# A change to a kernel

A Trainium2 kernel in raw Bass. Each change is traced through the code before it is run; then its result is given, and at the end why.

## The kernel

This version passes the check below. Parts that the changes do not touch are left out, as marked.

~~~python
import concourse.bass as bass
from concourse import mybir
from contextlib import ExitStack
F32 = mybir.dt.float32
F32R = mybir.dt.float32r
ALU = mybir.AluOpType
ACT = mybir.ActivationFunctionType
AX = mybir.AxisListType
P = 128
EPS = 1e-6
ZROW = 48
TENSOR_STEPS = ["cond_T", "bias_T", "mod_T", "qkv_bias", "gate_rows", "proj_bias", "mlp_bias"]
SCALAR_STEPS = ["exp_cond", "wqkv_hi", "wp_hi", "w1_hi", "w2_hi"]
VECTOR_STEPS = ["plus_one", "recip", "silu", "bias_T", "mod_msa", "mod_mlp", "scale_msa", "scale_mlp",
                "wqkv_lo", "qkv_bias", "gate_rows", "proj_bias", "gate_proj_bias", "gate_mlp_bias",
                "wp_lo", "mlp_bias"]
POOL_STEPS = ["minus_half", "eps", "ident_zero", "ident", "v_zero0", "v_zero1", "v_one0", "v_one1", "q_stack0", "k_stack0",
              "q_stack1", "k_stack1", "zero_rows", "w1_lo", "w2_lo"]
def done(steps, name):
    return steps.index(name) + 1
def adaln_block_kernel(nc, x, cond, w_qkv, b_qkv, w_proj, b_proj, w_ada, b_ada, w1, b1, w2, b2, out):
    B, T, C = x.shape
    F = w1.shape[1]
    H = 16
    D = C // H
    SCALE = float(D) ** -0.5
    KC = C // P
    NT = T // P
    FT = F // P
    HG = 4
    NCH = (H // HG) * NT
    NMX = (H // 2) * NT
    NF1 = FT // 2
    assert D == 16 and KC == 2 and NT == 2 and B % 2 == 0 and B >= 4
    R_ADA, R_QKV, R_B1 = 0, 6 * KC, 9 * KC
    NROW = R_B1 + FT
    SHIFT1, SCALE1, SHIFT2, SCALE2 = 0, KC, 3 * KC, 4 * KC
    qk_scr = nc.dram_tensor("qk_scratch", [4, C, T], F32, kind="Internal").ap()
    gate_scr = nc.dram_tensor("gate_scratch", [B, 4 * C], F32, kind="Internal").ap()
    max_scr = nc.dram_tensor("max_scratch", [2, 2, H, T], F32, kind="Internal").ap()
    ctx = ExitStack()
    with ctx:
        def sb(name, shape, dt=F32):
            return ctx.enter_context(nc.sbuf_tensor(name, shape, dt))
        def sem(name):
            return ctx.enter_context(nc.semaphore(name))
# ... lines 47 to 52 left out
        w2_hi = sb("w2_hi", [P, FT, C], F32R)
        w2_lo = sb("w2_lo", [P, FT, C], F32R)
# ... lines 55 to 59 left out
        g_hi = sb("g_hi", [P, FT, T], F32R)
        g_lo = sb("g_lo", [P, FT, T], F32R)
        x_in = sb("x_in", [P, NT, C])
        x_res = sb("x_res", [P, NT, C])
        x2 = sb("x2", [P, NT, C])
        prod = sb("prod", [P, NT, C])
        xn1 = sb("xn1", [P, NT, C])
        xn2 = sb("xn2", [P, NT, C])
        h1_hi = sb("h1_hi", [P, KC, T], F32R)
        h1_lo = sb("h1_lo", [P, KC, T], F32R)
        h2_hi = sb("h2_hi", [P, KC, T], F32R)
# ... lines 71 to 77 left out
        gates = sb("gates", [P, 4, C])
# ... lines 79 to 84 left out
        mv1 = sb("mv1", [P, NT, 2])
        mv2 = sb("mv2", [P, NT, 2])
        ve1 = sb("ve1", [P, NT])
        ve2 = sb("ve2", [P, NT])
        rstd1 = sb("rstd1", [P, NT])
        rstd2 = sb("rstd2", [P, NT])
        eps = sb("eps", [P, NT])
        minus_half = sb("minus_half", [P, NT])
        ident = sb("ident", [P, P])
# ... lines 94 to 105 left out
        w1_raw = probs_flat[:, 0:KC * F].rearrange("p (k n) -> p k n", k=KC)
        wqkv_raw = gelu_flat[:, 0:KC * 3 * C].rearrange("p (k n) -> p k n", k=KC)
        w2_raw = gelu_flat[:, 0:FT * C].rearrange("p (k n) -> p k n", k=FT)
        cond_sb = xn2[0:B, 0, :]
        bias_rows = xn2[0:NROW, 1, 0:P]
        rows = o_raw[0:B, :, :]
        row_bias = gates[0:B, :, :]
        ps = ctx.enter_context(nc.psum_tensor("ps", [P, 8, 512], F32))
        def halves(bank):
            return ps[:, bank, :].rearrange("p (a n) -> p a n", a=2)
        s_cond, s_bias, s_wada, s_wqkv, s_wp, s_rowb, s_w1, s_w2 = (
            sem(n) for n in ("s_cond", "s_bias", "s_wada", "s_wqkv", "s_wp", "s_rowb", "s_w1", "s_w2"))
        s_xin, s_xres, s_gates, s_gscr, s_qkscr, s_stack, s_mrow, s_mscr, s_zscr, s_out = (
            sem(n) for n in ("s_xin", "s_xres", "s_gates", "s_gscr", "s_qkscr", "s_stack", "s_mrow", "s_mscr", "s_zscr", "s_out"))
        t_set, a_set, v_set, p_set = (sem(n) for n in ("t_set", "a_set", "v_set", "p_set"))
        t_h1, t_qk, t_v, t_smax, t_m, t_st, t_pv, t_ot, t_ot2, t_proj, t_h2, t_f1, t_f2 = (
            sem(n) for n in ("t_h1", "t_qk", "t_v", "t_smax", "t_m", "t_st", "t_pv", "t_ot", "t_ot2",
                             "t_proj", "t_h2", "t_f1", "t_f2"))
        a_h1, a_qk, a_v, a_m, a_exp, a_oraw, a_oT, a_h2, a_gelu = (
            sem(n) for n in ("a_h1", "a_qk", "a_v", "a_m", "a_exp", "a_oraw", "a_oT", "a_h2", "a_gelu"))
        v_bn1, v_mv1, v_xn1, v_h1, v_qk, v_m, v_max, v_oraw, v_rec, v_otok, v_oT = (
            sem(n) for n in ("v_bn1", "v_mv1", "v_xn1", "v_h1", "v_qk", "v_m", "v_max", "v_oraw",
                             "v_rec", "v_otok", "v_oT"))
        v_prod, v_x2, v_bn2, v_mv2, v_xn2, v_h2, v_ghi, v_y = (
            sem(n) for n in ("v_prod", "v_x2", "v_bn2", "v_mv2", "v_xn2", "v_h2", "v_ghi", "v_y"))
        p_ve1, p_rstd1, p_ve2, p_rstd2, p_xres, p_x2g, p_glo, p_y = (
            sem(n) for n in ("p_ve1", "p_rstd1", "p_ve2", "p_rstd2", "p_xres", "p_x2g", "p_glo", "p_y"))
        DX = 16
        N_STACK = 7 * DX
        N_SCR = 4 * DX
        x_b = x.rearrange("b (t p) c -> b p t c", p=P)
        out_b = out.rearrange("b (t p) c -> b p t c", p=P)
        HEAD_START = {
            "sp": [(s_out, DX)],
            "pe": [(t_ot, 1), (t_ot2, 1), (t_proj, 1), (t_h2, 1), (t_f1, NF1), (t_f2, NT)],
            "act": [(a_gelu, FT)],
            "dve": [(v_ghi, NF1), (v_y, NT)],
            "pool": [(p_x2g, 1), (p_glo, NF1), (p_y, NT)],
        }
        def head_start(name, engine):
            for s, n in HEAD_START[name]:
                engine.sem_inc(s, n)
        block = ctx.enter_context(nc.Block())
        def batches(engine, step):
            with engine.Fori(0, (B - 2) // 2) as pair:
                step(pair * 2, 0, 2)
                step(pair * 2 + 1, 1, 2)
            step(B - 2, 0, 1)
            step(B - 1, 1, 0)
        @block.sync
        def _(sp):
            head_start("sp", sp)
            def of(dram, b):
                return dram[b] if isinstance(b, int) else dram[bass.ds(b, 1)].rearrange("a p t c -> (a p) t c")
            def load_x(b):
                if not (isinstance(b, int) and b == 0):
                    sp.wait_ge(v_xn1, b * NT)
                sp.dma_start(x_in[:, :, :], of(x_b, b)).then_inc(s_xin, DX)
            def stack(b, par):
                if isinstance(b, int) and b == 0:
                    sp.wait_ge(p_set, done(POOL_STEPS, "k_stack0"))
                    sp.wait_ge(p_set, done(POOL_STEPS, "zero_rows"))
                    for r in range(2):
                        sp.dma_start(max_scr[1, r], zero_rows[:, :]).then_inc(s_zscr, DX)
                    sp.wait_ge(s_zscr, 2 * DX)
                elif isinstance(b, int) and b == 1:
                    sp.wait_ge(p_set, done(POOL_STEPS, "k_stack1"))
                if not (isinstance(b, int) and b == 0):
                    sp.wait_ge(s_stack, b * N_STACK)
                sp.wait_ge(a_qk, b * 4 + 4)
                sp.wait_ge(v_qk, b * 4 + 4)
                for n, t in enumerate((qk_hi, qk_lo)):
                    for m in range(2):
                        sp.dma_start(qk_scr[2 * m + n].rearrange("(k p) t -> p k t", p=P),
                                     t[:, KC * m:KC * (m + 1), :].bitcast(F32)).then_inc(s_qkscr, DX)
                if not (isinstance(b, int) and b < 2):
                    sp.wait_ge(t_st, (b - 1) * NCH)
                sp.dma_start(q_stack[par][ZROW:ZROW + 2, :, :].bitcast(F32), max_scr[1]).then_inc(s_stack, DX)
                sp.wait_ge(s_qkscr, b * N_SCR + N_SCR)
                for dst, pieces in ((q_stack[par], (0, 1, 0)), (k_stack[par], (2, 2, 3))):
                    for r, piece in enumerate(pieces):
                        sp.dma_start(dst[D * r:D * (r + 1), :, :].bitcast(F32),
                                     qk_scr[piece].rearrange("(h d) t -> d h t", d=D)).then_inc(s_stack, DX)
            def max_rows(b, par):
                sp.wait_ge(a_m, b + 1)
                sp.wait_ge(v_m, b + 1)
                for r, t in enumerate((m_hi, m_lo)):
                    sp.dma_start(max_scr[0, r], t[:, :].bitcast(F32)).then_inc(s_mscr, DX)
                sp.wait_ge(s_mscr, b * 2 * DX + 2 * DX)
                sp.dma_start(q_stack[par][ZROW:ZROW + 2, :, :].bitcast(F32), max_scr[0]).then_inc(s_mrow, DX)
            sp.dma_start(cond_sb, cond).then_inc(s_cond, DX)
            for r0, v in ((R_ADA, b_ada), (R_QKV, b_qkv), (R_B1, b1)):
                n = v.shape[0] // P
                sp.dma_start(bias_rows[r0:r0 + n, :], v.rearrange("(r p) -> r p", p=P)).then_inc(s_bias, DX)
            load_x(0)
            sp.dma_start(wada_raw, w_ada.rearrange("(k p) n -> p k n", p=P)).then_inc(s_wada, DX)
# ... lines 202 to 214 left out
            sp.wait_ge(v_set, done(VECTOR_STEPS, "gate_mlp_bias"))
            sp.dma_start(gate_scr, rows.rearrange("b s c -> b (s c)")).then_inc(s_gscr, DX)
            sp.wait_ge(s_gscr, DX)
            max_rows(0, 0)
            def step(b, par, ahead):
                if ahead == 2:
                    load_x(b + 2)
                sp.wait_ge(p_y, b * NT + NT)
                gate_b = gate_scr[bass.ds(b, 1), :] if not isinstance(b, int) else gate_scr[b:b + 1, :]
                sp.dma_start(gates[:, :, :].rearrange("p s c -> p (s c)"),
                             gate_b.broadcast_to([P, 4 * C])).then_inc(s_gates, DX)
                sp.dma_start(x_res[:, :, :], of(x_b, b)).then_inc(s_xres, DX)
                if ahead == 2:
                    stack(b + 2, par)
                if ahead >= 1:
                    max_rows(b + 1, 1 - par)
                sp.wait_ge(p_y, b * NT + (NT + NT))
                sp.dma_start(of(out_b, b), x2[:, :, :]).then_inc(s_out, DX)
            batches(sp, step)
            sp.wait_ge(s_out, B * DX + DX)
        @block.tensor
        def _(pe):
            head_start("pe", pe)
            def three(out_ap, a_hi, a_lo, b_hi, b_lo, first, last):
                pe.matmul(out_ap, a_hi, b_hi, start=first, stop=False)
                pe.matmul(out_ap, a_hi, b_lo, start=False, stop=False)
                return pe.matmul(out_ap, a_lo, b_hi, start=False, stop=last)
            def norm_T(b):
                pe.wait_ge(v_xn1, b * NT + NT)
                for k in range(KC):
                    for t in range(NT):
                        last = pe.transpose(halves(0)[:, k, P * t:P * (t + 1)],
                                            xn1[:, t, P * k:P * (k + 1)], ident[:, :])
                last.then_inc(t_h1, 1)
            def qk_tiles(b, m, bank):
                pe.wait_ge(a_h1, b * KC + KC)
                pe.wait_ge(v_h1, b * KC + KC)
                for j in range(KC):
                    c = C * m + P * j
                    for k in range(KC):
                        last = three(halves(bank)[:, j, :], wqkv_hi[:, k, c:c + P], wqkv_lo[:, k, c:c + P],
                                     h1_hi[:, k, :], h1_lo[:, k, :], k == 0, k == KC - 1)
                last.then_inc(t_qk, 1)
            def v_tiles(b):
                for t in range(NT):
                    for k in range(KC):
                        tt = slice(P * t, P * (t + 1))
                        last = three(halves(2)[:, t, :], h1_hi[:, k, tt], h1_lo[:, k, tt],
                                     wqkv_hi[:, k, 2 * C:3 * C], wqkv_lo[:, k, 2 * C:3 * C],
                                     k == 0, k == KC - 1)
                last.then_inc(t_v, 1)
            def max_scores(b, par, s):
                t, hp = s // (H // 2), s % (H // 2)
                if s == 0:
                    pe.wait_ge(s_stack, b * N_STACK + N_STACK)
                if s >= 2:
                    pe.wait_ge(v_max, b * NMX + (s - 1))
                for u in range(2):
                    h = 2 * hp + u
                    last = pe.matmul(halves(4 + s % 2)[:, u, :], q_stack[par][:, h, P * t:P * (t + 1)],
                                     k_stack[par][:, h, :], start=True, stop=True)
                last.then_inc(t_smax, 1)
            def max_T(b):
                pe.wait_ge(v_max, b * NMX + NMX)
                for t in range(NT):
                    last = pe.transpose(ps[0:H, 5, P * t:P * (t + 1)], neg_max[:, t, :], ident[:, :])
                last.then_inc(t_m, 1)
            def scores(b, par, c):
                g, t = c // NT, c % NT
                if c >= 2:
                    pe.wait_ge(a_exp, b * NCH + (c - 1))
                for u in range(HG):
                    h = HG * g + u
                    last = pe.matmul(halves(2 * (c % 2) + u // 2)[:, u % 2, :],
                                     k_stack[par][:, h, P * t:P * (t + 1)], q_stack[par][:, h, :],
                                     start=True, stop=True)
                last.then_inc(t_st, 1)
            def p_v(b, par, c):
                g, t = c // NT, c % NT
                pe.wait_ge(a_exp, b * NCH + (c + 1))
                if c == 0:
                    pe.wait_ge(v_y, b * NT + NT)
                for u in range(HG):
                    last = pe.matmul(halves(6 + g // 2)[32 * u:32 * (u + 1), g % 2, :],
                                     v_ext[par][:, t, HG * g + u, :],
                                     probs[:, c % 4, T * u:T * (u + 1)],
                                     start=(t == 0), stop=(t == NT - 1))
                last.then_inc(t_pv, 1)
            pe.wait_ge(p_set, done(POOL_STEPS, "ident"))
            pe.wait_ge(s_cond, DX)
            for k in range(KC):
                last = pe.transpose(ps[:, 7, B * k:B * (k + 1)], cond_sb[:, P * k:P * (k + 1)], ident[0:B, 0:B])
            last.then_inc(t_set, 1)
            pe.wait_ge(s_bias, 3 * DX)
            pe.transpose(ps[:, 6, 0:NROW], bias_rows, ident[0:NROW, 0:NROW]).then_inc(t_set, 1)
            pe.wait_ge(v_set, done(VECTOR_STEPS, "silu"))
            pe.wait_ge(s_wada, DX)
# ... lines 312 to 358 left out
            pe.wait_ge(v_qk, 8)
            pe.wait_ge(a_set, done(SCALAR_STEPS, "w2_hi"))
            pe.wait_ge(p_set, done(POOL_STEPS, "w2_lo"))
            pe.wait_ge(v_set, done(VECTOR_STEPS, "mlp_bias"))
            pe.wait_ge(a_m, 1)
            pe.wait_ge(v_m, 1)
            def step(b, par, ahead):
                pe.wait_ge(s_mrow, b * DX + DX)
                pe.wait_ge(a_gelu, b * FT + FT)
                pe.wait_ge(a_v, b + 2 if ahead else b + 1)
                for c in range(NCH):
                    scores(b, par, c)
# ... lines 371 to 404 left out
                    v_tiles(b + 2)
                if ahead:
                    max_T(b + 1)
                pe.wait_ge(v_xn2, b * NT + NT)
                for k in range(KC):
                    for t in range(NT):
                        last = pe.transpose(halves(3)[:, k, P * t:P * (t + 1)], xn2[:, t, P * k:P * (k + 1)],
                                            ident[:, :])
                last.then_inc(t_h2, 1)
                if ahead == 2:
                    pe.wait_ge(a_qk, b * 4 + 12)
                    pe.wait_ge(v_qk, b * 4 + 12)
                if ahead:
                    pe.wait_ge(a_m, b + 2)
                    pe.wait_ge(v_m, b + 2)
                pe.wait_ge(a_h2, b * KC + KC)
                pe.wait_ge(v_h2, b * KC + KC)
                for f in range(FT):
                    for k in range(KC):
                        ff = slice(P * f, P * (f + 1))
                        last = three(halves((0, 1, 4, 5)[f // 2])[:, f % 2, :], w1_hi[:, k, ff],
                                     w1_lo[:, k, ff], h2_hi[:, k, :], h2_lo[:, k, :], k == 0, k == KC - 1)
                    if f % 2:
                        last.then_inc(t_f1, 1)
                for f in range(FT):
                    if f % 2 == 0:
                        pe.wait_ge(v_ghi, b * NF1 + (NF1 + f // 2 + 1))
                        pe.wait_ge(p_glo, b * NF1 + (NF1 + f // 2 + 1))
                    for t in range(NT):
                        tt = slice(P * t, P * (t + 1))
                        last = three(ps[:, 6 + t, 0:C], g_hi[:, f, tt], g_lo[:, f, tt],
                                     w2_hi[:, f, :], w2_lo[:, f, :], f == 0, f == FT - 1)
                        if f == FT - 1:
                            last.then_inc(t_f2, 1)
            batches(pe, step)
        @block.scalar
        def _(act):
            head_start("act", act)
            def of(b):
                return bass.ds(b, 1) if not isinstance(b, int) else slice(b, b + 1)
            def h1_part(b):
                act.wait_ge(t_h1, b + 1)
                if not (isinstance(b, int) and b == 0):
                    act.wait_ge(t_v, b)
                for k in range(KC):
                    act.activation(h1_hi[:, k, :], halves(0)[:, k, :], ACT.Copy,
                                   scale=mod_T[:, SCALE1 + k, of(b)]).then_inc(a_h1, 1)
            def qk_part(b, m):
                if m == 0 and not (isinstance(b, int) and b == 0):
                    act.wait_ge(s_qkscr, b * N_SCR)
                act.wait_ge(t_qk, b * 2 + (m + 1))
                for j in range(KC):
                    act.activation(qk_hi[:, KC * m + j, :], halves(1 - m)[:, j, :], ACT.Identity,
                                   bias=qkv_bias[:, KC * m + j, of(b)]).then_inc(a_qk, 1)
            def v_part(b, par):
                act.wait_ge(t_v, b + 1)
                act.activation(v_ext[par][:, :, :, 0:D],
                               halves(2).rearrange("p t (h d) -> p t h d", d=D), ACT.Copy).then_inc(a_v, 1)
            def m_part(b):
                act.wait_ge(t_m, b + 1)
                if not (isinstance(b, int) and b == 0):
                    act.wait_ge(s_mscr, b * 2 * DX)
                act.activation(m_hi[:, :], ps[0:H, 5, 0:T], ACT.Copy).then_inc(a_m, 1)
            act.wait_ge(t_set, done(TENSOR_STEPS, "cond_T"))
            act.activation(exp_c[:, :, :], ps[:, 7, 0:KC * B].rearrange("p (k b) -> p k b", k=KC), ACT.Exp,
# ... lines 470 to 487 left out
            act.wait_ge(s_w2, DX)
            act.activation(w2_hi[:, :, :], w2_raw, ACT.Copy).then_inc(a_set, 1)
            m_part(0)
            act.wait_ge(v_set, done(VECTOR_STEPS, "mlp_bias"))
            act.wait_ge(p_set, done(POOL_STEPS, "w2_lo"))
            act.wait_ge(t_set, done(TENSOR_STEPS, "mlp_bias"))
            def step(b, par, ahead):
                for c in range(NCH):
                    act.wait_ge(t_st, b * NCH + (c + 1))
                    if c >= 4:
                        act.wait_ge(t_pv, b * NCH + (c - 3))
                    act.activation(probs[:, c % 4, :], ps[:, 2 * (c % 2):2 * (c % 2) + 2, :]
                                   .rearrange("p a n -> p (a n)"), ACT.Exp, scale=SCALE).then_inc(a_exp, 1)
                act.wait_ge(t_pv, b * NCH + NCH // 2)
                act.wait_ge(t_ot, b + 1)
                act.activation(o_raw[:, 0:2, :], halves(6), ACT.Copy).then_inc(a_oraw, 1)
                if ahead == 2:
                    h1_part(b + 2)
                    qk_part(b + 2, 0)
                act.wait_ge(t_ot2, b + 2)
                act.wait_ge(t_proj, b + 1)
                act.activation(oT_hi[:, :, :], halves(6), ACT.Copy).then_inc(a_oT, 1)
                if ahead == 2:
                    qk_part(b + 2, 1)
                    v_part(b + 2, par)
                if ahead:
                    m_part(b + 1)
                act.wait_ge(t_h2, b + 2)
                act.wait_ge(t_f1, b * NF1 + NF1)
                for k in range(KC):
                    act.activation(h2_hi[:, k, :], halves(3)[:, k, :], ACT.Copy,
                                   scale=mod_T[:, SCALE2 + k, of(b)]).then_inc(a_h2, 1)
                act.wait_ge(v_ghi, b * NF1 + NF1)
                act.wait_ge(p_glo, b * NF1 + NF1)
                for f in range(FT):
                    if f % 2 == 0:
                        act.wait_ge(t_f1, b * NF1 + (NF1 + f // 2 + 1))
                    act.activation(gelu[:, f, :], halves((0, 1, 4, 5)[f // 2])[:, f % 2, :],
                                   ACT.Gelu_apprx_tanh, bias=mlp_bias[:, f, of(b)]).then_inc(a_gelu, 1)
            batches(act, step)
        @block.vector
        def _(dve):
            head_start("dve", dve)
            def of(b):
                return bass.ds(b, 1) if not isinstance(b, int) else slice(b, b + 1)
            def norm_stats(src, b, stats, mv, s_bn, s_mv, between):
                for t in range(NT):
                    dve.bn_stats(stats[:, t, :], src[:, t, :]).then_inc(s_bn, 1)
                dve.wait_ge(s_bn, b * NT + NT)
                between()
                for t in range(NT):
                    dve.bn_aggr(mv[:, t, :], stats[:, t, :]).then_inc(s_mv, 1)
            def norm_apply(src, b, mv, rstd, dst, s_rstd, s_xn):
                dve.wait_ge(s_rstd, b + 1)
                for t in range(NT):
                    dve.tensor_scalar(dst[:, t, :], src[:, t, :], mv[:, t, 0:1], rstd[:, t:t + 1],
                                      ALU.subtract, ALU.mult).then_inc(s_xn, 1)
            def norm1_stats(b, between=lambda: None):
                dve.wait_ge(s_xin, b * DX + DX)
                norm_stats(x_in, b, stats1, mv1, v_bn1, v_mv1, between)
            def norm1_apply(b):
                if not (isinstance(b, int) and b == 0):
                    dve.wait_ge(t_h1, b)
                norm_apply(x_in, b, mv1, rstd1, xn1, p_rstd1, v_xn1)
            def h1_part(b):
                if not (isinstance(b, int) and b == 0):
                    dve.wait_ge(t_v, b)
                dve.wait_ge(a_h1, b * KC + KC)
                for k in range(KC):
                    dve.scalar_tensor_tensor(h1_lo[:, k, :], halves(0)[:, k, :], mod_T[:, SCALE1 + k, of(b)],
                                             h1_hi[:, k, :].bitcast(F32), ALU.mult, ALU.subtract
                                             ).then_inc(v_h1, 1)
            def qk_part(b, m):
                if m == 0 and not (isinstance(b, int) and b == 0):
                    dve.wait_ge(s_qkscr, b * N_SCR)
                dve.wait_ge(a_qk, b * 4 + (KC * m + KC))
                for j in range(KC):
                    n = KC * m + j
                    dve.scalar_tensor_tensor(qk_lo[:, n, :], halves(1 - m)[:, j, :], qkv_bias[:, n, of(b)],
                                             qk_hi[:, n, :].bitcast(F32), ALU.add, ALU.subtract
                                             ).then_inc(v_qk, 1)
            def reduce_max(b, s):
                t, hp = s // (H // 2), s % (H // 2)
                if s == 0 and not (isinstance(b, int) and b == 0):
                    dve.wait_ge(t_m, b)
                dve.wait_ge(t_smax, b * NMX + (s + 1))
                dve.tensor_reduce(neg_max[:, t, 2 * hp:2 * hp + 2], halves(4 + s % 2), AX.X, ALU.max,
                                  negate=True).then_inc(v_max, 1)
            def m_part(b):
                dve.wait_ge(a_m, b + 1)
                if not (isinstance(b, int) and b == 0):
                    dve.wait_ge(s_mscr, b * 2 * DX)
                dve.tensor_tensor(m_lo[:, :], ps[0:H, 5, 0:T], m_hi[:, :].bitcast(F32), ALU.subtract
                                  ).then_inc(v_m, 1)
            def wide(ap2, n):
                return ap2.unsqueeze(2).broadcast_to([ap2.shape[0], ap2.shape[1], n])
            dve.wait_ge(a_set, done(SCALAR_STEPS, "exp_cond"))
            dve.tensor_scalar(exp_c[:, :, :], exp_c[:, :, :], 1.0, None, ALU.add).then_inc(v_set, 1)
            dve.wait_ge(v_set, done(VECTOR_STEPS, "plus_one"))
            dve.reciprocal(cond_T[:, :, :], exp_c[:, :, :]).then_inc(v_set, 1)
            dve.wait_ge(v_set, done(VECTOR_STEPS, "recip"))
            dve.tensor_tensor(silu_T[:, :, :], ps[:, 7, 0:KC * B].rearrange("p (k b) -> p k b", k=KC),
                              cond_T[:, :, :], ALU.mult).then_inc(v_set, 1)
            dve.wait_ge(t_set, done(TENSOR_STEPS, "bias_T"))
            dve.tensor_copy(bias_T[:, :], ps[:, 6, 0:NROW]).then_inc(v_set, 1)
            norm1_stats(0)
            norm1_apply(0)
            dve.wait_ge(v_set, done(VECTOR_STEPS, "bias_T"))
            dve.wait_ge(t_set, done(TENSOR_STEPS, "mod_T"))
            for m0 in (SHIFT1, SHIFT2):
                dve.tensor_tensor(mod_T[:, m0:m0 + 2 * KC, :],
                                  ps[:, 4, B * m0:B * (m0 + 2 * KC)].rearrange("p (m b) -> p m b", b=B),
                                  wide(bias_T[:, m0:m0 + 2 * KC], B), ALU.add).then_inc(v_set, 1)
            dve.wait_ge(v_set, done(VECTOR_STEPS, "mod_mlp"))
            for m0 in (SCALE1, SCALE2):
# ... lines 603 to 610 left out
            dve.tensor_tensor(qkv_bias[:, :, :], ps[:, 3, 0:3 * KC * B].rearrange("p (m b) -> p m b", b=B),
                              wide(bias_T[:, R_QKV:R_QKV + 3 * KC], B), ALU.add).then_inc(v_set, 1)
            norm1_stats(1)
            norm1_apply(1)
# ... lines 615 to 619 left out
            qk_part(1, 1)
            dve.wait_ge(s_rowb, 4 * DX)
            dve.wait_ge(t_set, done(TENSOR_STEPS, "gate_rows"))
            dve.tensor_tensor(rows[:, 0:2, :], halves(5)[0:B], row_bias[:, 0:2, :], ALU.add
                              ).then_inc(v_set, 1)
            dve.wait_ge(t_set, done(TENSOR_STEPS, "proj_bias"))
            dve.tensor_tensor(rows[:, 2, :], ps[0:B, 6, 0:C], row_bias[:, 2, :], ALU.add
                              ).then_inc(v_set, 1)
            dve.wait_ge(v_set, done(VECTOR_STEPS, "proj_bias"))
            dve.tensor_tensor(rows[:, 2, :], rows[:, 2, :], rows[:, 0, :], ALU.mult).then_inc(v_set, 1)
            dve.tensor_tensor(rows[:, 3, :], row_bias[:, 3, :], rows[:, 1, :], ALU.mult).then_inc(v_set, 1)
            dve.wait_ge(a_set, done(SCALAR_STEPS, "wp_hi"))
            dve.tensor_tensor(wp_lo[:, :, :], wp_raw, wp_hi[:, :, :].bitcast(F32), ALU.subtract
                              ).then_inc(v_set, 1)
# ... lines 634 to 636 left out
            dve.tensor_tensor(mlp_bias[:, :, :], ps[:, 7, 0:FT * B].rearrange("p (m b) -> p m b", b=B),
                              wide(bias_T[:, R_B1:R_B1 + FT], B), ALU.add).then_inc(v_set, 1)
            m_part(0)
            dve.wait_ge(s_gscr, DX)
            def gate(n):
                return gates[:, n:n + 1, :].broadcast_to([P, NT, C])
            def step(b, par, ahead):
                if ahead:
                    for s in range(NMX):
                        if ahead == 2 and s == NMX // 2:
                            norm1_stats(b + 2, lambda: reduce_max(b + 1, s))
                        else:
                            reduce_max(b + 1, s)
                        if ahead == 2 and s == NMX // 2 + 2:
                            norm1_apply(b + 2)
                dve.wait_ge(t_pv, b * NCH + NCH)
                dve.wait_ge(t_ot, b + 1)
                dve.tensor_copy(o_raw[:, 2:4, :], halves(7)).then_inc(v_oraw, 1)
                if ahead == 2:
                    h1_part(b + 2)
                dve.wait_ge(t_ot, b + 2)
                o_ps = ps[:, 2:4, :].rearrange("p t (h e) -> p (t h) e", e=32)
                dve.reciprocal(den_rec[:, :], o_ps[:, :, D]).then_inc(v_rec, 1)
                dve.wait_ge(v_rec, b + 1)
                dve.wait_ge(t_ot2, b + 1)
                dve.tensor_tensor(o_tok[:, :, :].rearrange("p t (h d) -> p (t h) d", d=D), o_ps[:, :, 0:D],
                                  wide(den_rec[:, :], D), ALU.mult).then_inc(v_otok, 1)
                if ahead == 2:
                    qk_part(b + 2, 0)
                dve.wait_ge(a_oT, b + 1)
                dve.wait_ge(t_proj, b + 1)
                dve.tensor_tensor(oT_lo[:, :, :], halves(6), oT_hi[:, :, :].bitcast(F32), ALU.subtract
                                  ).then_inc(v_oT, 1)
                if ahead == 2:
                    qk_part(b + 2, 1)
                dve.wait_ge(t_proj, b + 2)
                dve.wait_ge(s_gates, b * DX + DX)
                dve.wait_ge(p_y, b * NT + NT)
                dve.tensor_tensor(prod[:, :, :], halves(7), gate(0), ALU.mult).then_inc(v_prod, 1)
                dve.wait_ge(v_prod, b + 1)
                dve.wait_ge(p_xres, b + 1)
                dve.wait_ge(s_out, b * DX + DX)
                dve.tensor_tensor(x2[:, :, :], prod[:, :, :], x_res[:, :, :], ALU.add).then_inc(v_x2, 1)
                dve.wait_ge(v_x2, b + 1)
                norm_stats(x2, b, stats2, mv2, v_bn2, v_mv2, (lambda: m_part(b + 1)) if ahead else lambda: None)
                dve.wait_ge(t_h2, b + 1)
                norm_apply(x2, b, mv2, rstd2, xn2, p_rstd2, v_xn2)
                dve.wait_ge(a_h2, b * KC + KC)
                for k in range(KC):
                    dve.scalar_tensor_tensor(h2_lo[:, k, :], halves(3)[:, k, :], mod_T[:, SCALE2 + k, of(b)],
                                             h2_hi[:, k, :].bitcast(F32), ALU.mult, ALU.subtract
                                             ).then_inc(v_h2, 1)
                dve.wait_ge(t_f2, b * NT + NT)
                for j in range(NF1):
                    dve.wait_ge(a_gelu, b * FT + (FT + 2 * j + 2))
                    dve.tensor_copy(g_hi[:, 2 * j:2 * j + 2, :], gelu[:, 2 * j:2 * j + 2, :]).then_inc(v_ghi, 1)
                for t in range(NT):
                    dve.wait_ge(t_f2, b * NT + (NT + t + 1))
                    dve.tensor_tensor(prod[:, t, :], ps[:, 6 + t, 0:C], gates[:, 1, :], ALU.mult
                                      ).then_inc(v_y, 1)
            batches(dve, step)
        @block.gpsimd
        def _(pool):
            head_start("pool", pool)
            def rstd_of(b, mv, ve, rstd, s_mv, s_ve, s_rstd):
                pool.wait_ge(s_mv, b * NT + NT)
                pool.tensor_tensor(ve[:, :], mv[:, :, 1], eps[:, :], ALU.add).then_inc(s_ve, 1)
                pool.wait_ge(s_ve, b + 1)
                pool.tensor_tensor(rstd[:, :], ve[:, :], minus_half[:, :], ALU.pow).then_inc(s_rstd, 1)
            def rstd1_of(b):
                rstd_of(b, mv1, ve1, rstd1, v_mv1, p_ve1, p_rstd1)
            pool.memset(minus_half[:, :], -0.5).then_inc(p_set, 1)
            pool.memset(eps[:, :], EPS).then_inc(p_set, 1)
            pool.memset(ident[:, :], 0.0).then_inc(p_set, 1)
            pool.wait_ge(p_set, done(POOL_STEPS, "ident_zero"))
            pool.affine_select(out=ident[:, :], in_=ident[:, :], compare_op=ALU.not_equal, fill=1.0, base=0,
                               pattern=[[-1, P]], channel_multiplier=1).then_inc(p_set, 1)
            rstd1_of(0)
            for i in range(2):
                pool.memset(v_ext[i][:, :, :, D:32], 0.0).then_inc(p_set, 1)
            pool.wait_ge(p_set, done(POOL_STEPS, "v_zero1"))
            for i in range(2):
                pool.memset(v_ext[i][:, :, :, D:D + 1], 1.0).then_inc(p_set, 1)
            for i in range(2):
                pool.memset(q_stack[i][:, :, :].bitcast(F32), 0.0).then_inc(p_set, 1)
                pool.memset(k_stack[i][:, :, :].bitcast(F32), 1.0).then_inc(p_set, 1)
                if i == 0:
                    rstd1_of(1)
            pool.memset(zero_rows[:, :], 0.0).then_inc(p_set, 1)
            pool.wait_ge(a_set, done(SCALAR_STEPS, "w1_hi"))
            pool.tensor_tensor(w1_lo[:, :, :], w1_raw, w1_hi[:, :, :].bitcast(F32), ALU.subtract
                               ).then_inc(p_set, 1)
            pool.wait_ge(a_set, done(SCALAR_STEPS, "w2_hi"))
            pool.tensor_tensor(w2_lo[:, :, :], w2_raw, w2_hi[:, :, :].bitcast(F32), ALU.subtract
                               ).then_inc(p_set, 1)
            def step(b, par, ahead):
                pool.wait_ge(s_gates, b * DX + DX)
                pool.wait_ge(s_xres, b * DX + DX)
                pool.tensor_tensor(x_res[:, :, :], x_res[:, :, :], gates[:, 2:3, :].broadcast_to([P, NT, C]),
                                   ALU.add).then_inc(p_xres, 1)
                if ahead == 2:
                    rstd1_of(b + 2)
                rstd_of(b, mv2, ve2, rstd2, v_mv2, p_ve2, p_rstd2)
                pool.tensor_tensor(x_res[:, :, :], x2[:, :, :], gates[:, 3:4, :].broadcast_to([P, NT, C]),
                                   ALU.add).then_inc(p_x2g, 1)
                for j in range(NF1):
                    jj = slice(2 * j, 2 * j + 2)
                    pool.wait_ge(v_ghi, b * NF1 + (NF1 + j + 1))
                    if j == 0:
                        pool.wait_ge(t_f2, b * NT + NT)
                    pool.tensor_tensor(g_lo[:, jj, :], gelu[:, jj, :], g_hi[:, jj, :].bitcast(F32),
                                       ALU.subtract).then_inc(p_glo, 1)
                pool.wait_ge(v_xn2, b * NT + NT)
                pool.wait_ge(p_x2g, b + 2)
                for t in range(NT):
                    pool.wait_ge(v_y, b * NT + (NT + t + 1))
                    pool.tensor_tensor(x2[:, t, :], prod[:, t, :], x_res[:, t, :], ALU.add).then_inc(p_y, 1)
            batches(pool, step)
_INS = ['x', 'cond_1024', 'L0_cond_w_qkv', 'L0_cond_b_qkv', 'L0_cond_w_proj', 'L0_cond_b_proj',
        'L0_cond_w_ada', 'L0_cond_b_ada', 'L0_cond_w1', 'L0_cond_b1', 'L0_cond_w2', 'L0_cond_b2']
def kernel(**inputs):
    import numpy as _np
    import concourse.bacc as _bacc
    from concourse import mybir as _mybir
    from concourse.bass_utils import run_bass_kernel_spmd as _run
    nc = _bacc.Bacc("TRN2", target_bir_lowering=False, num_devices=1)
    arrays, args = {}, []
    for name in _INS:
        a = _np.ascontiguousarray(inputs[name])
        arrays[f"in_{name}_dram"] = a
        args.append(nc.dram_tensor(f"in_{name}_dram", a.shape, _mybir.dt.from_np(a.dtype), kind="ExternalInput").ap())
    shape = inputs['x'].shape
    args.append(nc.dram_tensor("out_0_dram", shape, _mybir.dt.from_np(_np.dtype('float32')), kind="ExternalOutput").ap())
    adaln_block_kernel(nc, *args)
    r = _run(nc, [arrays], core_ids=[0])
    return r.results[0]["out_0_dram"]
~~~

## The check

Each version is built for the chip and then run in the instruction-level simulator with its race detector on. The run must end, and the outputs must be finite and agree with the reference within bounds. A version can fail by a data race, a semaphore race, a deadlock, NaN or inf, wrong values, a read of memory that it has not written, or a refusal by the build. The simulator fills memory that was never written with NaN and refuses most reads of bytes that still belong to an earlier tile. The race detector takes semaphore waits and drains, with what follows from them, as order. Queue order serves between TensorE's matmuls and transposes, except in the row-tile case below; on another engine it does not order a compute instruction's write after an earlier compute instruction's read, whatever the distance. It also counts as data races, when nothing orders them, two engines on one PSUM bank and 32-partition quadrant, reads included; two matmuls from different row tiles of one tiling mode into one bank and quadrant; and two Pool instructions in which different Q7 cores both read or both write the same 16 partitions, the cores being counted from each operand's start partition. A wait on an engine's compute instruction covers its earlier compute instructions. Most reads of SBUF or PSUM bytes last written under another tensor's name are refused, padding included.

## Change 1, to the kernel above

~~~diff
--- before.py
+++ after.py
@@ -31,7 +31,7 @@
     NCH = (H // HG) * NT
     NMX = (H // 2) * NT
     NF1 = FT // 2
-    assert D == 16 and KC == 2 and NT == 2 and B % 2 == 0 and B >= 4
+    assert D == 16 and KC == 2 and NT == 2 and B % 2 == 0 and B >= 6
     R_ADA, R_QKV, R_B1 = 0, 6 * KC, 9 * KC
     NROW = R_B1 + FT
     SHIFT1, SCALE1, SHIFT2, SCALE2 = 0, KC, 3 * KC, 4 * KC
@@ -62,9 +62,9 @@
         x_in = sb("x_in", [P, NT, C])
         x_res = sb("x_res", [P, NT, C])
         x2 = sb("x2", [P, NT, C])
-        prod = sb("prod", [P, NT, C])
-        xn1 = sb("xn1", [P, NT, C])
-        xn2 = sb("xn2", [P, NT, C])
+        result = sb("result", [P, NT, C])
+        x2g = sb("x2g", [P, NT, C])
+        xn = sb("xn", [P, NT, C])
         h1_hi = sb("h1_hi", [P, KC, T], F32R)
         h1_lo = sb("h1_lo", [P, KC, T], F32R)
         h2_hi = sb("h2_hi", [P, KC, T], F32R)
@@ -106,8 +106,8 @@
         w1_raw = probs_flat[:, 0:KC * F].rearrange("p (k n) -> p k n", k=KC)
         wqkv_raw = gelu_flat[:, 0:KC * 3 * C].rearrange("p (k n) -> p k n", k=KC)
         w2_raw = gelu_flat[:, 0:FT * C].rearrange("p (k n) -> p k n", k=FT)
-        cond_sb = xn2[0:B, 0, :]
-        bias_rows = xn2[0:NROW, 1, 0:P]
+        cond_sb = xn[0:B, 0, :]
+        bias_rows = xn[0:NROW, 1, 0:P]
         rows = o_raw[0:B, :, :]
         row_bias = gates[0:B, :, :]
         ps = ctx.enter_context(nc.psum_tensor("ps", [P, 8, 512], F32))
@@ -115,8 +115,8 @@
             return ps[:, bank, :].rearrange("p (a n) -> p a n", a=2)
         s_cond, s_bias, s_wada, s_wqkv, s_wp, s_rowb, s_w1, s_w2 = (
             sem(n) for n in ("s_cond", "s_bias", "s_wada", "s_wqkv", "s_wp", "s_rowb", "s_w1", "s_w2"))
-        s_xin, s_xres, s_gates, s_gscr, s_qkscr, s_stack, s_mrow, s_mscr, s_zscr, s_out = (
-            sem(n) for n in ("s_xin", "s_xres", "s_gates", "s_gscr", "s_qkscr", "s_stack", "s_mrow", "s_mscr", "s_zscr", "s_out"))
+        s_xin, s_xres, s_gmsa, s_gmlp, s_gscr, s_qkscr, s_stack, s_mrow, s_mscr, s_zscr, s_out = (
+            sem(n) for n in ("s_xin", "s_xres", "s_gmsa", "s_gmlp", "s_gscr", "s_qkscr", "s_stack", "s_mrow", "s_mscr", "s_zscr", "s_out"))
         t_set, a_set, v_set, p_set = (sem(n) for n in ("t_set", "a_set", "v_set", "p_set"))
         t_h1, t_qk, t_v, t_smax, t_m, t_st, t_pv, t_ot, t_ot2, t_proj, t_h2, t_f1, t_f2 = (
             sem(n) for n in ("t_h1", "t_qk", "t_v", "t_smax", "t_m", "t_st", "t_pv", "t_ot", "t_ot2",
@@ -139,15 +139,19 @@
             "sp": [(s_out, DX)],
             "pe": [(t_ot, 1), (t_ot2, 1), (t_proj, 1), (t_h2, 1), (t_f1, NF1), (t_f2, NT)],
             "act": [(a_gelu, FT)],
-            "dve": [(v_ghi, NF1), (v_y, NT)],
+            "dve": [(v_ghi, NF1), (v_y, NT), (v_x2, 1)],
             "pool": [(p_x2g, 1), (p_glo, NF1), (p_y, NT)],
         }
         def head_start(name, engine):
             for s, n in HEAD_START[name]:
                 engine.sem_inc(s, n)
         block = ctx.enter_context(nc.Block())
+        def first(b):
+            return isinstance(b, int) and b == 0
         def batches(engine, step):
-            with engine.Fori(0, (B - 2) // 2) as pair:
+            step(0, 0, 2)
+            step(1, 1, 2)
+            with engine.Fori(1, (B - 2) // 2) as pair:
                 step(pair * 2, 0, 2)
                 step(pair * 2 + 1, 1, 2)
             step(B - 2, 0, 1)
@@ -161,6 +165,13 @@
                 if not (isinstance(b, int) and b == 0):
                     sp.wait_ge(v_xn1, b * NT)
                 sp.dma_start(x_in[:, :, :], of(x_b, b)).then_inc(s_xin, DX)
+            def load_gates(b, n, s_g):
+                gate_b = gate_scr[bass.ds(b, 1), :] if not isinstance(b, int) else gate_scr[b:b + 1, :]
+                sp.dma_start(gates[:, 2 * n:2 * n + 2, :].rearrange("p s c -> p (s c)"),
+                             gate_b[:, 2 * C * n:2 * C * (n + 1)].broadcast_to([P, 2 * C])).then_inc(s_g, DX)
+            def store(b):
+                sp.wait_ge(p_y, b * NT + (NT + NT))
+                sp.dma_start(of(out_b, b), result[:, :, :]).then_inc(s_out, DX)
             def stack(b, par):
                 if isinstance(b, int) and b == 0:
                     sp.wait_ge(p_set, done(POOL_STEPS, "k_stack0"))
@@ -219,18 +230,18 @@
             def step(b, par, ahead):
                 if ahead == 2:
                     load_x(b + 2)
-                sp.wait_ge(p_y, b * NT + NT)
-                gate_b = gate_scr[bass.ds(b, 1), :] if not isinstance(b, int) else gate_scr[b:b + 1, :]
-                sp.dma_start(gates[:, :, :].rearrange("p s c -> p (s c)"),
-                             gate_b.broadcast_to([P, 4 * C])).then_inc(s_gates, DX)
+                sp.wait_ge(v_x2, b + 1)
+                load_gates(b, 0, s_gmsa)
                 sp.dma_start(x_res[:, :, :], of(x_b, b)).then_inc(s_xres, DX)
                 if ahead == 2:
                     stack(b + 2, par)
                 if ahead >= 1:
                     max_rows(b + 1, 1 - par)
-                sp.wait_ge(p_y, b * NT + (NT + NT))
-                sp.dma_start(of(out_b, b), x2[:, :, :]).then_inc(s_out, DX)
+                if not first(b):
+                    store(b - 1)
+                load_gates(b, 1, s_gmlp)
             batches(sp, step)
+            store(B - 1)
             sp.wait_ge(s_out, B * DX + DX)
         @block.tensor
         def _(pe):
@@ -244,7 +255,7 @@
                 for k in range(KC):
                     for t in range(NT):
                         last = pe.transpose(halves(0)[:, k, P * t:P * (t + 1)],
-                                            xn1[:, t, P * k:P * (k + 1)], ident[:, :])
+                                            xn[:, t, P * k:P * (k + 1)], ident[:, :])
                 last.then_inc(t_h1, 1)
             def qk_tiles(b, m, bank):
                 pe.wait_ge(a_h1, b * KC + KC)
@@ -292,14 +303,23 @@
             def p_v(b, par, c):
                 g, t = c // NT, c % NT
                 pe.wait_ge(a_exp, b * NCH + (c + 1))
-                if c == 0:
-                    pe.wait_ge(v_y, b * NT + NT)
                 for u in range(HG):
                     last = pe.matmul(halves(6 + g // 2)[32 * u:32 * (u + 1), g % 2, :],
                                      v_ext[par][:, t, HG * g + u, :],
                                      probs[:, c % 4, T * u:T * (u + 1)],
                                      start=(t == 0), stop=(t == NT - 1))
                 last.then_inc(t_pv, 1)
+            def mlp_out(b):
+                for f in range(FT):
+                    if f % 2 == 0:
+                        pe.wait_ge(v_ghi, b * NF1 + (NF1 + f // 2 + 1))
+                        pe.wait_ge(p_glo, b * NF1 + (NF1 + f // 2 + 1))
+                    for t in range(NT):
+                        tt = slice(P * t, P * (t + 1))
+                        last = three(ps[:, (6, 4)[t], 0:C], g_hi[:, f, tt], g_lo[:, f, tt],
+                                     w2_hi[:, f, :], w2_lo[:, f, :], f == 0, f == FT - 1)
+                        if f == FT - 1:
+                            last.then_inc(t_f2, 1)
             pe.wait_ge(p_set, done(POOL_STEPS, "ident"))
             pe.wait_ge(s_cond, DX)
             for k in range(KC):
@@ -405,10 +425,12 @@
                     v_tiles(b + 2)
                 if ahead:
                     max_T(b + 1)
+                if not first(b):
+                    mlp_out(b - 1)
                 pe.wait_ge(v_xn2, b * NT + NT)
                 for k in range(KC):
                     for t in range(NT):
-                        last = pe.transpose(halves(3)[:, k, P * t:P * (t + 1)], xn2[:, t, P * k:P * (k + 1)],
+                        last = pe.transpose(halves(3)[:, k, P * t:P * (t + 1)], xn[:, t, P * k:P * (k + 1)],
                                             ident[:, :])
                 last.then_inc(t_h2, 1)
                 if ahead == 2:
@@ -417,6 +439,7 @@
                 if ahead:
                     pe.wait_ge(a_m, b + 2)
                     pe.wait_ge(v_m, b + 2)
+                pe.wait_ge(v_y, b * NT + NT)
                 pe.wait_ge(a_h2, b * KC + KC)
                 pe.wait_ge(v_h2, b * KC + KC)
                 for f in range(FT):
@@ -426,17 +449,8 @@
                                      w1_lo[:, k, ff], h2_hi[:, k, :], h2_lo[:, k, :], k == 0, k == KC - 1)
                     if f % 2:
                         last.then_inc(t_f1, 1)
-                for f in range(FT):
-                    if f % 2 == 0:
-                        pe.wait_ge(v_ghi, b * NF1 + (NF1 + f // 2 + 1))
-                        pe.wait_ge(p_glo, b * NF1 + (NF1 + f // 2 + 1))
-                    for t in range(NT):
-                        tt = slice(P * t, P * (t + 1))
-                        last = three(ps[:, 6 + t, 0:C], g_hi[:, f, tt], g_lo[:, f, tt],
-                                     w2_hi[:, f, :], w2_lo[:, f, :], f == 0, f == FT - 1)
-                        if f == FT - 1:
-                            last.then_inc(t_f2, 1)
             batches(pe, step)
+            mlp_out(B - 1)
         @block.scalar
         def _(act):
             head_start("act", act)
@@ -548,7 +562,7 @@
             def norm1_apply(b):
                 if not (isinstance(b, int) and b == 0):
                     dve.wait_ge(t_h1, b)
-                norm_apply(x_in, b, mv1, rstd1, xn1, p_rstd1, v_xn1)
+                norm_apply(x_in, b, mv1, rstd1, xn, p_rstd1, v_xn1)
             def h1_part(b):
                 if not (isinstance(b, int) and b == 0):
                     dve.wait_ge(t_v, b)
@@ -620,14 +634,14 @@
             qk_part(1, 1)
             dve.wait_ge(s_rowb, 4 * DX)
             dve.wait_ge(t_set, done(TENSOR_STEPS, "gate_rows"))
-            dve.tensor_tensor(rows[:, 0:2, :], halves(5)[0:B], row_bias[:, 0:2, :], ALU.add
+            dve.tensor_tensor(rows[:, 0:3:2, :], halves(5)[0:B], row_bias[:, 0:2, :], ALU.add
                               ).then_inc(v_set, 1)
             dve.wait_ge(t_set, done(TENSOR_STEPS, "proj_bias"))
-            dve.tensor_tensor(rows[:, 2, :], ps[0:B, 6, 0:C], row_bias[:, 2, :], ALU.add
+            dve.tensor_tensor(rows[:, 1, :], ps[0:B, 6, 0:C], row_bias[:, 2, :], ALU.add
                               ).then_inc(v_set, 1)
             dve.wait_ge(v_set, done(VECTOR_STEPS, "proj_bias"))
-            dve.tensor_tensor(rows[:, 2, :], rows[:, 2, :], rows[:, 0, :], ALU.mult).then_inc(v_set, 1)
-            dve.tensor_tensor(rows[:, 3, :], row_bias[:, 3, :], rows[:, 1, :], ALU.mult).then_inc(v_set, 1)
+            dve.tensor_tensor(rows[:, 1, :], rows[:, 1, :], rows[:, 0, :], ALU.mult).then_inc(v_set, 1)
+            dve.tensor_tensor(rows[:, 3, :], row_bias[:, 3, :], rows[:, 2, :], ALU.mult).then_inc(v_set, 1)
             dve.wait_ge(a_set, done(SCALAR_STEPS, "wp_hi"))
             dve.tensor_tensor(wp_lo[:, :, :], wp_raw, wp_hi[:, :, :].bitcast(F32), ALU.subtract
                               ).then_inc(v_set, 1)
@@ -640,6 +654,13 @@
             dve.wait_ge(s_gscr, DX)
             def gate(n):
                 return gates[:, n:n + 1, :].broadcast_to([P, NT, C])
+            def mlp_gate(b):
+                dve.wait_ge(s_gmlp, b * DX + DX)
+                dve.wait_ge(s_out, b * DX + DX)
+                for t in range(NT):
+                    dve.wait_ge(t_f2, b * NT + (NT + t + 1))
+                    dve.tensor_tensor(result[:, t, :], ps[:, (6, 4)[t], 0:C], gates[:, 2, :], ALU.mult
+                                      ).then_inc(v_y, 1)
             def step(b, par, ahead):
                 if ahead:
                     for s in range(NMX):
@@ -670,17 +691,18 @@
                 if ahead == 2:
                     qk_part(b + 2, 1)
                 dve.wait_ge(t_proj, b + 2)
-                dve.wait_ge(s_gates, b * DX + DX)
-                dve.wait_ge(p_y, b * NT + NT)
-                dve.tensor_tensor(prod[:, :, :], halves(7), gate(0), ALU.mult).then_inc(v_prod, 1)
+                dve.wait_ge(s_gmsa, b * DX + DX)
+                dve.wait_ge(p_x2g, b + 1)
+                dve.tensor_tensor(x2[:, :, :], halves(7), gate(0), ALU.mult).then_inc(v_prod, 1)
                 dve.wait_ge(v_prod, b + 1)
                 dve.wait_ge(p_xres, b + 1)
-                dve.wait_ge(s_out, b * DX + DX)
-                dve.tensor_tensor(x2[:, :, :], prod[:, :, :], x_res[:, :, :], ALU.add).then_inc(v_x2, 1)
-                dve.wait_ge(v_x2, b + 1)
+                dve.tensor_tensor(x2[:, :, :], x2[:, :, :], x_res[:, :, :], ALU.add).then_inc(v_x2, 1)
+                dve.wait_ge(v_x2, b + 2)
                 norm_stats(x2, b, stats2, mv2, v_bn2, v_mv2, (lambda: m_part(b + 1)) if ahead else lambda: None)
                 dve.wait_ge(t_h2, b + 1)
-                norm_apply(x2, b, mv2, rstd2, xn2, p_rstd2, v_xn2)
+                norm_apply(x2, b, mv2, rstd2, xn, p_rstd2, v_xn2)
+                if not first(b):
+                    mlp_gate(b - 1)
                 dve.wait_ge(a_h2, b * KC + KC)
                 for k in range(KC):
                     dve.scalar_tensor_tensor(h2_lo[:, k, :], halves(3)[:, k, :], mod_T[:, SCALE2 + k, of(b)],
@@ -690,11 +712,8 @@
                 for j in range(NF1):
                     dve.wait_ge(a_gelu, b * FT + (FT + 2 * j + 2))
                     dve.tensor_copy(g_hi[:, 2 * j:2 * j + 2, :], gelu[:, 2 * j:2 * j + 2, :]).then_inc(v_ghi, 1)
-                for t in range(NT):
-                    dve.wait_ge(t_f2, b * NT + (NT + t + 1))
-                    dve.tensor_tensor(prod[:, t, :], ps[:, 6 + t, 0:C], gates[:, 1, :], ALU.mult
-                                      ).then_inc(v_y, 1)
             batches(dve, step)
+            mlp_gate(B - 1)
         @block.gpsimd
         def _(pool):
             head_start("pool", pool)
@@ -703,6 +722,11 @@
                 pool.tensor_tensor(ve[:, :], mv[:, :, 1], eps[:, :], ALU.add).then_inc(s_ve, 1)
                 pool.wait_ge(s_ve, b + 1)
                 pool.tensor_tensor(rstd[:, :], ve[:, :], minus_half[:, :], ALU.pow).then_inc(s_rstd, 1)
+            def final_sum(b):
+                pool.wait_ge(p_x2g, b + 2)
+                for t in range(NT):
+                    pool.wait_ge(v_y, b * NT + (NT + t + 1))
+                    pool.tensor_tensor(result[:, t, :], result[:, t, :], x2g[:, t, :], ALU.add).then_inc(p_y, 1)
             def rstd1_of(b):
                 rstd_of(b, mv1, ve1, rstd1, v_mv1, p_ve1, p_rstd1)
             pool.memset(minus_half[:, :], -0.5).then_inc(p_set, 1)
@@ -730,14 +754,18 @@
             pool.tensor_tensor(w2_lo[:, :, :], w2_raw, w2_hi[:, :, :].bitcast(F32), ALU.subtract
                                ).then_inc(p_set, 1)
             def step(b, par, ahead):
-                pool.wait_ge(s_gates, b * DX + DX)
+                pool.wait_ge(s_gmsa, b * DX + DX)
                 pool.wait_ge(s_xres, b * DX + DX)
-                pool.tensor_tensor(x_res[:, :, :], x_res[:, :, :], gates[:, 2:3, :].broadcast_to([P, NT, C]),
+                pool.tensor_tensor(x_res[:, :, :], x_res[:, :, :], gates[:, 1:2, :].broadcast_to([P, NT, C]),
                                    ALU.add).then_inc(p_xres, 1)
                 if ahead == 2:
                     rstd1_of(b + 2)
                 rstd_of(b, mv2, ve2, rstd2, v_mv2, p_ve2, p_rstd2)
-                pool.tensor_tensor(x_res[:, :, :], x2[:, :, :], gates[:, 3:4, :].broadcast_to([P, NT, C]),
+                if not first(b):
+                    final_sum(b - 1)
+                pool.wait_ge(p_y, b * NT + NT)
+                pool.wait_ge(s_gmlp, b * DX + DX)
+                pool.tensor_tensor(x2g[:, :, :], x2[:, :, :], gates[:, 3:4, :].broadcast_to([P, NT, C]),
                                    ALU.add).then_inc(p_x2g, 1)
                 for j in range(NF1):
                     jj = slice(2 * j, 2 * j + 2)
@@ -746,12 +774,8 @@
                         pool.wait_ge(t_f2, b * NT + NT)
                     pool.tensor_tensor(g_lo[:, jj, :], gelu[:, jj, :], g_hi[:, jj, :].bitcast(F32),
                                        ALU.subtract).then_inc(p_glo, 1)
-                pool.wait_ge(v_xn2, b * NT + NT)
-                pool.wait_ge(p_x2g, b + 2)
-                for t in range(NT):
-                    pool.wait_ge(v_y, b * NT + (NT + t + 1))
-                    pool.tensor_tensor(x2[:, t, :], prod[:, t, :], x_res[:, t, :], ALU.add).then_inc(p_y, 1)
             batches(pool, step)
+            final_sum(B - 1)
 _INS = ['x', 'cond_1024', 'L0_cond_w_qkv', 'L0_cond_b_qkv', 'L0_cond_w_proj', 'L0_cond_b_proj',
         'L0_cond_w_ada', 'L0_cond_b_ada', 'L0_cond_w1', 'L0_cond_b1', 'L0_cond_w2', 'L0_cond_b2']
 def kernel(**inputs):
~~~

### Trace

1. Hunks in order.
 - The assert becomes `B >= 6`.
 - `prod`, `xn1` and `xn2` become `result`, `x2g` and `xn`. `cond_sb` and `bias_rows` move into `xn`.
 - `s_gates` splits into `s_gmsa` and `s_gmlp`.
 - `v_x2` gains a head start of 1.
 - `batches` peels steps 0 and 1, and the loop starts at pair 1.
 - SP: the gates load in two halves, and `store(b - 1)` runs in step b.
 - PE: `p_v` drops its `v_y` wait. `mlp_out(b - 1)` moves into step b, with `mlp_out(B - 1)` after the loop, and its banks go from 6, 7 to 6, 4. A `v_y` wait now stands before the w1 matmuls.
 - DVE: gate rows are reordered, x2 is formed in place, and `mlp_gate(b - 1)` writes `result`.
 - Pool: `final_sum(b - 1)` and `x2g` are added.

2. Batches. For B = 8, steps 0 and 1 are peeled, `Fori(1, 3)` gives 2..5, then 6 and 7 follow. Each batch runs once. The printed text does not give B, so whether the assert fires depends on an input not shown. The loop form and the author's new bound point to B of at least 6.

3. Is `xn` overwritten early during setup? PE reads `cond_sb`, then `bias_rows`, which increments `t_set`. DVE runs `dve.wait_ge(t_set, done(TENSOR_STEPS, "bias_T"))` before `norm1_apply(0)`. `norm1_apply(1)` waits for `t_h1` at 1. Both overwrites are ordered.

4. Sharing `xn` in steady state. In step b, `norm1_apply(b + 2)` follows the read for norm 2 of batch b-1. DVE passed `a_h2 >= b*KC` in step b-1, ACT issues that after `t_h2 >= b+1`, and this counts the h2 transposes of b-1. In the other direction, `norm_apply(x2, b, ...)` writes `xn` after `h1_part(b + 2)` waited for `a_h1`, which ACT signals after `t_h1 >= b+3`. So the norm 1 transposes of b+2 have been read out by then.

5. x2 in place. The new write `x2 = halves(7) * gate(0)` must follow Pool's read of the old x2. `dve.wait_ge(p_x2g, b + 1)` counts the head start plus b batches, so x2g of b-1 is finished. DVE's own earlier read in `norm_apply` is covered by the chain `v_xn2`, `t_h2`, `a_h2`, on which DVE waited in step b-1. The add waits for `v_prod >= b+1`. `v_x2 >= b+2` matches the new head start.

6. Gates. Originally row 0 was gate_msa, row 1 gate_mlp, row 2 the projection bias product and row 3 the mlp bias product. Now `rows[:, 0:3:2, :]` fills 0 and 2, row 1 is proj_bias times row 0, and row 3 is row_bias 3 times row 2. The uses match: `gate(0)`, `gates[:, 1:2]` into x_res, `gates[:, 2]` in `mlp_gate`, `gates[:, 3:4]` into x2g. The first half is reloaded after `v_x2 >= b+1`, which follows both its readers of b-1. The second half is reloaded after `store(b-1)`, whose `p_y` follows `v_y` and `p_x2g`.

7. Could the shift by one batch deadlock?
 - Step 3, DVE: `norm_apply(3)` needs rstd2 of 3, which Pool makes before `final_sum(2)`. `mlp_gate(2)` needs `s_gmlp >= 3*DX`, from SP's step 2. It also needs `s_out >= 3*DX`: one head start and stores 0 and 1, and `store(1)` is also in SP's step 2.
 - It needs `t_f2` from `mlp_out(2)`, which PE runs in step 3 before its `v_xn2` wait. That needs `v_ghi` and `p_glo` of batch 2, made in step 2.
 - PE's new `v_y >= 3*NT + NT` is met by `mlp_gate(2)`, which precedes DVE's `h2_lo`. No cycle shows in the printed lines.

8. Does `result` stay safe? `mlp_gate(b-1)` writes after `s_out >= b*DX`, so the store of b-2 has landed. `final_sum` waits for `v_y` per row and for `p_x2g >= b+1`, so both inputs exist. x2g is rewritten after `pool.wait_ge(p_y, b * NT + NT)`. Its first write precedes its first read.

9. Banks 6 and 7 without the removed `v_y` wait in `p_v`. Bank 6 was last read by `mlp_gate(b-2)`, and PE waited for `v_y >= (b-1)*NT + NT` in step b-1, which covers it. Bank 7's x2 multiply of b-1 precedes `v_xn2` of b-1, on which PE also waited. Both close. Part of PE's step, lines 371 to 404, is left out, so the bank 6 waits around proj are unseen.

10. Bank 4, the new target of `ps[:, (6, 4)[t], 0:C]`. Inside step b, `mlp_out(b - 1)` follows `max_T(b + 1)`, whose `v_max` wait covers every DVE read of banks 4 and 5. The gelu reads of b-1 are covered by `pe.wait_ge(a_gelu, b * FT + FT)` at the top of step b. At b = B-1 there is no `max_T`, and the `a_gelu` wait still closes the gelu reads. In-loop use holds.

11. What covers the same bank for the trailing `mlp_out(B - 1)`? It follows step B-1 directly, whose last PE work is the w1 matmuls into `halves((0, 1, 4, 5)[f // 2])`. Bank 4 thus holds f = 4, 5 of batch B-1, which ACT must read: `act.activation(gelu[:, f, :], halves((0, 1, 4, 5)[f // 2])...`. There is no top-of-step `a_gelu` wait ahead of this call.
 - At f = 0 the waits are `v_ghi >= (B-1)*NF1 + NF1 + 1` and the same count for `p_glo`. The first comes from DVE's j = 0 copy, which waits for `a_gelu >= (B-1)*FT + FT + 2`: only gelu of f = 0 and 1. Pool's j = 0 subtract waits on that same `v_ghi` and on `t_f2` of B-2.
 - So with t = 1 the first matmul writes bank 4, columns 0..255, all quadrants, `start=True`, while nothing orders it after the gelu of f = 4 and 5.

12. Does another wait close it? `a_gelu` reaches PE only through `v_ghi`, and f = 4, 5 are implied only at j = 2, that is when PE's f = 4 starts. The earlier `v_y`, `a_h2` and `v_h2` waits come before the w1 matmuls, so they say nothing about gelu of B-1. The old code used banks 6 and 7, which gelu never reads. The Trainium skill's PSUM page makes two engines on one bank and quadrant a collision, not something the hardware arbitrates. The f = 4 half would also be overwritten if ACT were late.

13. Weighing. The unordered pair is PE's bank 4 write at f = 0, t = 1 of `mlp_out(B - 1)` against ACT's reads of f = 4, 5. It is missing from the order on every schedule, although in time ACT may often finish first and the numbers may be right. No deadlock or uninitialised read was found ahead of it. The forecast is a data race reported in the final drain of the pipeline.

Verdict before the run: it fails with a data race (chance of passing: 6 in 100).

### Result

The version failed with a data race.

~~~text
PsumBankConflict: PSUM bank conflict (core 0): PE WRITE(ps) and the earlier Activation READ(ps) both use PSUM bank 4, partitions 0-31, and nothing orders them: the earlier instruction is Activation instruction #227 and engine PE is only synchronized with Activation instructions through #223.
Prior Instruction I-3164 : ACT Activation out=[dt.float32@gelu_set+1280:[[2048, 128], [1, 256]]] in=[dt.float32@ps_set+2304:[[4096, 128], [1, 256]], dt.float32@mlp_bias_set+47:[[64, 128], [1, 1]], 1, 0] func=ActivationFunctionType.Gelu_apprx_tanh  update:S[a_gelu]++1
Current Instruction I-2478 :  PE Matmult out=[dt.float32@ps_set+2048:[[4096, 128], [1, 256]]] in=[dt.float32r@w2_hi_set:[[2048, 128], [1, 256]], dt.float32r@g_hi_set+128:[[2048, 128], [1, 128]]] start_tensor_calc=True stop_tensor_calc=False tile_size=(128, 128) tile_position=(0, 0) 
~~~

## Trying a fix

Step 11 found this fault. The PE output at `ps_set+2048` is its t = 1 write; the Activation read at `ps_set+2304`, #227, is gelu f = 5, and #223 is f = 1. Before `mlp_out(B - 1)`, PE must wait for all gelu reads of the last batch.

~~~diff
--- before.py
+++ after.py
@@ -451,4 +451,5 @@
                         last.then_inc(t_f1, 1)
             batches(pe, step)
+            pe.wait_ge(a_gelu, B * FT + FT)
             mlp_out(B - 1)
         @block.scalar
~~~

The head start gives `a_gelu` FT and the B batches add FT each, so `B * FT + FT` is exactly its final count and covers every gelu read of bank 4. ACT needs only the w1 matmuls, already issued, and earlier `v_ghi` and `p_glo` counts, so no cycle arises. Bank 6 and the earlier bank 4 reads are covered by the `v_y` wait. The main risk is a second fault, perhaps around the left-out lines. Chance of passing: 88 in 100.

The patched version passed the check.

The pass confirms that waiting for the final `a_gelu` count closes the conflict; the patched version was not run on a chip. It cures the fault but adds more order than needed. The cause's "must wait for all gelu reads of the last batch" is too strong: f = 0 to 5 suffice, since f = 6 and 7 use bank 5. The patch gives up overlap of those two gelu reads with the first output matmuls.

## Why change 1 failed

The deciding rule is the Trainium skill's PSUM page: two engines must not use one bank and quadrant at once, disjoint columns included. A chip can collide, or lose f = 4's unread values in columns 0..255; the timing on a chip is not run.

Before the change, the output matmuls wrote banks 6 and 7, which gelu does not read, so they needed no wait for the later gelu reads.

The trace in hindsight. The forecast was right. Step 11 decided it, and step 12 checked that no other wait closes it. One false claim: step 10's "whose `v_max` wait covers every DVE read of banks 4 and 5". `m_part(b + 1)` reads bank 5 after `max_T`; `mlp_out` does not write bank 5, so nothing follows from it. Step 2's assumed B = 8 is settled: the message gives gelu rows of 2048 = 8*256, so FT = 8, and `mlp_bias` rows of 64 = 8*8. Step 9 rested partly on left-out lines; the patched version reports no fault there. No second fault showed.

To carry over. When a change delays a stage by one loop step and drains it after the loop, check which waits of the loop's next step ordered its accesses after those of other engines, and that the trailing call has the same order from those waits or from others, especially if the stage also moved to a PSUM bank another engine is still reading.
